# A change to a kernel

A Trainium2 kernel in raw Bass. Each change is traced through the code before it is run; then its result is given, and at the end why.

## The inputs

From the reference program:

~~~python
kernel_name = 'mk_hybrid_d1_jaxref_r8_6378d1'
~~~

The reference program's inputs, by name, type and shape:

~~~text
L0_attn_a_x: float32 [2, 1024, 512]
L0_attn_a_bv_q: float32 [4, 128]
L0_attn_a_bv_k: float32 [4, 128]
L0_attn_a_bv_v: float32 [4, 128]
L0_attn_b_Wqkv: float32 [512, 544]
L0_attn_b_Wo: float32 [512, 512]
L0_ffn_weight: float32 [512, 512]
L0_ffn_bias: float32 [512]
L0_ffn_gate_w: float32 [8, 512]
L0_ffn_in_channel_scale: float32 [8, 512]
L0_ffn_out_channel_scale: float32 [8, 512]
~~~

## The kernel

This version passes the check below. Parts that the changes do not touch are left out, as marked.

~~~python
from contextlib import ExitStack
import numpy as np
import concourse.bass as bass
import concourse.mybir as mybir
F32 = mybir.dt.float32
F32R = mybir.dt.float32r
BF16 = mybir.dt.bfloat16
ALU = mybir.AluOpType
ACT = mybir.ActivationFunctionType
AX = mybir.AxisListType
B, T, D = 2, 1024, 512
P = 128
NT = T // P
KT = D // P
CH = 512
NC = T // CH
# ... lines 17 to 32 stand in the diff
    def add(who, kind, *args):
        count[who] += 1
        units.append(dict(kind=kind, args=args, who=who, order=count[who], k=len(units), slot=len(units) % NPAIR))
        return units[-1]
    stages = {}
    for b in range(B):
        s = []
        for h in range(HA):
            for c in range(NC):
                for i in range(0, TPC * (c + 1), 2):
# ... lines 43 to 49 stand in the diff
    return units, stages
def ffn_units(add):
    s = [add("dve", "logits"), add("act", "rT")]
    for c in range(NC):
        s += [add("dve", "ins", c, kp) for kp in range(KT // 2)]
        s += [add("dve", "out", t) for t in range(TPC * c, TPC * c + TPC)]
    return s
# ... lines 57 to 63 stand in the diff
        main = [(half, kt) for half in range(2) for kt in range(qt + 1)]
        ahead = max_units(qt + 2) + [("unit", "mt", qt + 2)] if qt + 2 < NT else []
        if qt == 0:
# ... lines 67 to 73 stand in the diff
            waiting.append((qt, half, kt))
# ... lines 75 to 81 left out
    ev = put_off(ev)
# ... lines 83 to 108 left out
def build(nc, x_in, bv_q, bv_k, bv_v, wqkv_in, wo_in, w_in, bias_in, gate_in, ics_in, ocs_in, cq_in, ramp_in, out):
    units, stages = plan_units()
    with ExitStack() as ctx:
        def sb(name, shape, dt=F32):
            return ctx.enter_context(nc.sbuf_tensor(name, shape, dt))
        def psum(name, shape, dt=F32):
            return ctx.enter_context(nc.psum_tensor(name, shape, dt))
# ... lines 116 to 138 stand in the diff
        ones1 = sb("ones1", [1, P])
# ... lines 140 to 142 left out
        negtriT = sb("negtriT", [P, P], BF16)
# ... lines 144 to 149 left out
        lsub = sb("lsub", [P, NT, E])
        lexp = sb("lexp", [P, NT, E])
# ... lines 152 to 163 stand in the diff
            v = work[:, at:at + n]
            if len(shape) > 1:
                v = v.rearrange(f"p ({' '.join(names)}) -> p {' '.join(names)}", **dict(zip(names[1:], shape[1:])))
            return v
# ... lines 168 to 175 left out
        at = 2 * KT * D
        bv, hard, bsg, bdf, bnd = (area(at + 3 * P * i, 3, P)[0:HA] for i in range(5))
        at += 15 * P
        qks = area(at, P)[0:HA]
# ... lines 180 to 196 stand in the diff
        x_loaded = [sem(f"x_loaded{i}") for i in range(NT // 2)]
# ... lines 198 to 203 stand in the diff
        setup_pe = sem("setup_pe")
        setup_out = sem("setup_out")
        sign_ready = sem("sign_ready")
        pads_ready = sem("pads_ready")
        filled = sem("filled")
        act_took = sem("act_took")
        dve_took = sem("dve_took")
# ... lines 211 to 221 left out
        av_done = sem("av_done")
# ... lines 223 to 235 stand in the diff
        ot_ready = sem("ot_ready")
        rec_ready = sem("rec_ready")
# ... lines 238 to 240 left out
        def took_at(u):
            return took[u["who"]], u["order"]
        def pairs_of(b, stage, kind):
            s = stages[b, stage]
            us = [e[1] if isinstance(e, tuple) else e for e in s if not isinstance(e, tuple) or e[0] == "unit"]
            return [u for u in us if u["kind"] == kind]
        exp_units = {(b,) + u["args"]: u for b in range(B) for u in pairs_of(b, "attn_b", "exp")}
        mt_units = {(b,) + u["args"]: u for b in range(B) for u in pairs_of(b, "attn_b", "mt")}
        ot_units = {(b,) + u["args"]: u for b in range(B) for u in pairs_of(b, "attn_b", "ot")}
# ... lines 250 to 255 stand in the diff
            return b * PV_PER + qt * (qt + 1) + half * (qt + 1) + kt
        def diag_widths(c, i):
            return max(i * P - c * CH, 0)
        @block.sync
        def _(eng):
            xv = x_in.rearrange("b (t p) d -> b p t d", p=P)
            ov = out.rearrange("b (t p) d -> b p t d", p=P)
            for b in range(B):
                for t in range(0, NT, 2):
# ... lines 265 to 275 stand in the diff
            for done in stored:
                eng.wait_ge(done, 16 * B)
        @block.gpsimd
        def _(eng):
# ... lines 280 to 282 left out
            eng.memset(negtriT[:, :], 0.0).then_inc(const_ready, 1)
# ... lines 284 to 286 left out
            eng.affine_select(out=ident[:, :], in_=ident[:, :], compare_op=ALU.not_equal, fill=1.0,
                              base=0, pattern=[[-1, P]], channel_multiplier=1).then_inc(const_ready, 1)
            eng.affine_select(out=sel[:, :, :], in_=sel[:, :, :], compare_op=ALU.not_equal, fill=1.0,
                              base=0, pattern=[[-1, HA], [0, P]], channel_multiplier=1).then_inc(const_ready, 1)
            eng.affine_select(out=negtri[:, :], in_=negtri[:, :], compare_op=ALU.is_ge, fill=NEG,
                              base=0, pattern=[[-1, P]], channel_multiplier=1).then_inc(const_ready, 1)
            eng.affine_select(out=negtriT[:, :], in_=negtriT[:, :], compare_op=ALU.is_ge, fill=NEG,
# ... lines 294 to 312 stand in the diff
                    n = LN * b + l
                    eng.wait_ge(ln_var, n + 1)
                    eng.tensor_tensor(rstd[:, :], ve[:, :], neghalf[:, :], ALU.pow).then_inc(ln_rstd, 1)
                    if l == 0:
                        eng.wait_ge(setup_out, 2)
                        for t in range(NT):
                            eng.wait_ge(xn_ready, n * NT + t + 1)
                            eng.tensor_tensor(va[:, t, :], xn[:, t, :], vbc[:, :], ALU.mult).then_inc(va_ready, 1)
# ... lines 321 to 334 left out
                    if l in (1, 3):
                        f = 2 * b + l // 2
                        for t in range(NT):
                            eng.wait_ge(xn_ready, n * NT + t + 1)
                            if f == 0 and t == 0:
# ... lines 340 to 350 stand in the diff
            eng.dma_start(bv[:, 0, :], bv_q).then_inc(bind_loaded, 16)
            eng.dma_start(bv[:, 1, :], bv_k).then_inc(bind_loaded, 16)
# ... lines 353 to 364 stand in the diff
            def turn_in(n):
                for t in range(NT):
                    eng.wait_ge(xn_turned, n * NT + t + 1)
                    eng.activation(xnT[:, :, t * P:(t + 1) * P],
                                   aux[t % 2][:, :].rearrange("p (k q) -> p k q", k=KT), ACT.Copy
# ... lines 370 to 381 stand in the diff
                        m = 2 * c + kp
                        eng.wait_ge(dve_took, u["order"])
                        if c >= 1 and kp == 0:
                            eng.wait_ge(filled, pairs_of(b, stage, "out")[TPC * c - 1]["k"] + 1)
                        eng.activation(h_hi[:, 2 * kp:2 * kp + 2, :], hf[:, m % 2, :, :], ACT.Copy
                                       ).then_inc(hi_ready, 1)
                    if u["kind"] == "out":
                        t = u["args"][0]
                        eng.wait_ge(filled, u["k"] + 1)
# ... lines 391 to 393 left out
            for b in range(B):
# ... lines 395 to 409 left out
                turn_in(LN * b + 1)
# ... lines 411 to 423 stand in the diff
                for n, u in enumerate(exp_list[b]):
                    eng.wait_ge(filled, u["k"] + 1)
                    if n >= NPB:
                        qt, half, kt, _ = exp_list[b][n - NPB]["args"]
                        eng.wait_ge(pv_done, pv_index(b, qt, half, kt) + 1)
                    eng.activation(pb[:, n % NPB, :, :], pair[u["slot"]][:, :, :], ACT.Exp).then_inc(act_took, 1)
# ... lines 430 to 432 left out
        def _(eng):
            def room(u):
                if u["k"] >= NPAIR:
                    eng.wait_ge(*took_at(units[u["k"] - NPAIR]))
# ... lines 437 to 445 left out
            def ffn(b, stage, f):
                n = LN * b + (1 if stage == "ffn0" else 3)
                for u in stages[b, stage]:
                    room(u)
                    bank = pair[u["slot"]]
                    if u["kind"] == "logits":
                        for t in range(NT):
                            eng.wait_ge(xnT_ready, n * NT + t + 1)
                            for kt in range(KT):
# ... lines 455 to 476 stand in the diff
                                            start=(m == 0), stop=(m == len(parts) - 1))
                    mm.then_inc(filled, 1)
            eng.wait_ge(const_ready, 11)
            eng.wait_ge(bind_step, 7)
            eng.transpose(aux[0][:, 0:HA], qks[:, :], ident[0:HA, 0:HA]).then_inc(setup_pe, 1)
# ... lines 482 to 488 stand in the diff
            mm.then_inc(setup_pe, 1)
            eng.wait_ge(sign_ready, 1)
            for kt in range(KT):
                for o in range(KT):
                    mm = eng.transpose(pair[1 + kt // 2][:, kt % 2, o * P:(o + 1) * P], wsg[:, o, kt * P:(kt + 1) * P],
                                       ident[:, :])
                mm.then_inc(setup_pe, 1)
            eng.wait_ge(setup_out, 4 + KT)
            for b in range(B):
# ... lines 498 to 515 left out
                for u in us:
# ... lines 517 to 524 left out
                    mm.then_inc(filled, 1)
                    if i0 + 2 == TPC * (c + 1) and m >= 1:
                        weigh(m - 1)
                weigh(HA * NC - 1)
                turn(LN * b + 1)
# ... lines 530 to 536 stand in the diff
                    if u["kind"] == "v":
                        for t in range(NT):
                            for kt in range(KT):
# ... lines 540 to 551 stand in the diff
                eng.wait_ge(*took_at(pairs_of(b, "qkv", "v")[-1]))
                for e in stages[b, "attn_b"]:
                    if e[0] == "pv":
                        _, qt, half, kt = e
# ... lines 556 to 566 stand in the diff
                        mm.then_inc(pv_done, 1)
                        continue
                    u = e[1]
# ... lines 570 to 582 stand in the diff
                            for i in range(2):
                                mm = eng.matmul(bank[:, i, w - P:w], identb[:, :], negtri[:, :], start=False, stop=True)
                    elif u["kind"] == "mt":
                        qt = u["args"][0]
                        if qt < TPC:
                            eng.wait_ge(*took_at(max_last[b, qt]))
                        else:
# ... lines 590 to 611 stand in the diff
                        eng.wait_ge(*took_at(ot_units[b, qt, 1]))
                        for kt in range(KT):
                            mm = eng.transpose(bank[:, 0, kt * P:(kt + 1) * P], att[:, qt % 2, kt * P:(kt + 1) * P],
                                               ident[:, :])
                    else:
                        qt = u["args"][0]
                        eng.wait_ge(*took_at(tt_units[b, qt]))
# ... lines 619 to 625 left out
        def _(eng):
# ... lines 627 to 643 left out
            eng.tensor_copy(wqk[:, :], aux[0][:, 0:HA]).then_inc(setup_out, 1)
# ... lines 645 to 647 left out
            eng.tensor_copy(bias_bc[:, :], pair[0][:, 0, :]).then_inc(setup_out, 1)
            eng.tensor_copy(gateT[:, :, :], pair[0][:, 1, 0:KT * E].rearrange("p (k e) -> p k e", e=E)
                            ).then_inc(setup_out, 1)
# ... lines 651 to 656 stand in the diff
                    eng.bn_stats(st[:, t, :], x[:, t, :]).then_inc(ln_stats, 1)
# ... lines 658 to 661 left out
                eng.tensor_scalar(ve[:, :], mv[:, :, 1], EPS, None, ALU.add).then_inc(ln_var, 1)
                eng.wait_ge(ln_rstd, n + 1)
                for t in range(NT):
                    eng.tensor_scalar(xn[:, t, :], x[:, t, :], mv[:, t, 0:1], rstd[:, t:t + 1],
                                      ALU.subtract, ALU.mult).then_inc(xn_ready, 1)
            def ffn(b, stage, f):
                for u in stages[b, stage]:
                    bank = pair[u["slot"]]
                    if u["kind"] == "logits":
# ... lines 671 to 687 stand in the diff
                        eng.wait_ge(filled, u["k"] + 1)
# ... lines 689 to 691 left out
                        eng.tensor_tensor(hf[:, m % 2, :, :], bank[:, :, :],
                                          xnT[:, 2 * kp:2 * kp + 2, c * CH:(c + 1) * CH], ALU.mult
                                          ).then_inc(dve_took, 1)
# ... lines 695 to 707 left out
            for b in range(B):
# ... lines 709 to 719 left out
                norm(LN * b + 1, lambda t: eng.wait_ge(xa_added, (b + 1) * HA * NC))
                ffn(b, "ffn0", 2 * b)
# ... lines 722 to 734 stand in the diff
                        if kt == qt:
                            n = (b * NT + qt) * 2 + half
                            eng.wait_ge(pv_done, pv_index(b, qt, half, kt) + 1)
                            if qt > 0:
                                eng.wait_ge(filled, ot_units[b, qt - 1, half]["k"] + 1)
                            eng.tensor_copy(otS[:, half, :], aux[half][:, :]).then_inc(ot_ready, 1)
                        continue
                    u = e[1]
                    bank = pair[u["slot"]]
                    if u["kind"] == "exp":
# ... lines 745 to 759 stand in the diff
                                eng.tensor_tensor(nmx[:, qt % 2, :], mx[:, qt % 2, 0, :], mx[:, qt % 2, 1, :], ALU.min
                                                  ).then_inc(max_ready, 1)
# ... lines 762 to 778 stand in the diff
                        eng.tensor_copy(attT[:, qt % 2, :], bank[:, 0, :]).then_inc(dve_took, 1)
                    elif u["kind"] == "wo":
                        qt = u["args"][0]
# ... lines 782 to 799 stand in the diff
# ... lines 800 to 804 left out
    cq, ramp = constants()
    arrays["slope_rows_dram"], arrays["position_rows_dram"] = cq, ramp
    args = [nc.dram_tensor(n, a.shape, mybir.dt.from_np(a.dtype), kind="ExternalInput").ap() for n, a in arrays.items()]
# ... lines 808 to 811 left out
~~~

## The check

Each version is built for the chip and then run in the instruction-level simulator with its race detector on. The run must end, and the outputs must be finite and agree with the reference within bounds. A version can fail by a data race, a semaphore race, a deadlock, NaN or inf, wrong values, a read of memory that it has not written, or a refusal by the build. The simulator fills memory that was never written with NaN and refuses most reads of bytes that still belong to an earlier tile.

## Change 1, to the kernel above

~~~diff
--- before.py
+++ after.py
@@ -17,16 +17,20 @@
 TPC = CH // P
 HA = 4
 HB, DH = 32, 16
-QD = 4
-G = HB // QD
-QR = P // QD
+HP = P // 2
+G = HB // 2
+GQ = 4
+QR = 32
 E = 8
 EPS = 1e-5
 NEG = -1e30
-R_OFF, R_SLOPE, R_MAX = DH, DH + 1, DH + 2
+R_SLOPE, R_OFF, R_MAX = 3 * DH, 3 * DH + 2, 3 * DH + 4
+ROWS = R_MAX + 2
+NQS = 3
+RS = 64
 NPAIR = 3
 NPB = 6
-WORK = G * T + P * (NT * (NT + 1) // 2) + NPB * 2 * CH
+WORK = 2 * HA * T + 4 * TPC * CH
 LAG = 2
 def plan_units():
     units, count = [], {"act": 0, "dve": 0}
@@ -43,7 +47,8 @@
                     s.append(add("act", "sig", h, c, i))
         stages[b, "attn_a"] = s
         stages[b, "ffn0"] = ffn_units(add)
-        s = [add("dve", "q", g) for g in range(G)] + [add("act", "k"), add("act", "v")]
+        s = [add("dve", "q", 0, 0), add("dve", "q", 0, 1), add("act", "k"), add("act", "v"),
+             add("dve", "q", 1, 0), add("dve", "q", 1, 1)]
         stages[b, "qkv"] = s
         stages[b, "attn_b"] = softmax_events(add)
         stages[b, "ffn1"] = ffn_units(add)
@@ -57,7 +62,7 @@
 def softmax_events(add):
     ev = []
     def max_units(qt):
-        return [("unit", "max", qt, c, g, jp) for c in range(qt // TPC + 1) for g in range(G) for jp in range(2)]
+        return [("unit", "max", qt, c, g) for c in range(qt // TPC + 1) for g in range(G)]
     first = max_units(0) + [("unit", "mt", 0)] + max_units(1) + [("unit", "mt", 1)]
     waiting = []
     for qt in range(NT):
@@ -67,7 +72,7 @@
             ev += first
         done = 0
         for n, (half, kt) in enumerate(main):
-            ev += [("unit", "exp", qt, half, kt, jp) for jp in range(2)]
+            ev += [("unit", "exp", qt, half, kt, gp) for gp in range(2)]
             upto = len(ahead) * (n + 1) // len(main)
             ev += ahead[done:upto]
             done = upto
@@ -116,23 +121,31 @@
         def sem(name):
             return ctx.enter_context(nc.semaphore(name))
         x = sb("x", [P, NT, D])
-        xn = sb("xn", [P, NT, D])
         xnT = sb("xnT", [P, KT, T])
-        work = sb("work", [P, WORK])
-        h_hi = sb("h_hi", [P, KT, CH], F32R)
-        h_lo = sb("h_lo", [P, KT, CH], F32R)
+        h_split = sb("h_split", [P, 2, KT, CH], F32R)
+        h_hi, h_lo = h_split[:, 0, :, :], h_split[:, 1, :, :]
+        with nc.sbuf_tensor("xn", [P, NT, D], F32) as xn:
+            pass
+        qT_hi = sb("qT_hi", [P, KT, T], F32R)
+        qT_lo = h_split[:, :, :, :].rearrange("p a k n -> p (a k n)").rearrange("p (k t) -> p k t", t=T)
+        with nc.sbuf_tensor("work", [P, WORK], F32) as work:
+            pass
+        qs = sb("qs", [P, NQS, G, 2 * P], F32R)
+        kst_all = sb("kst_all", [P, P * (NT * (NT + 1) // 2)], F32R)
+        pb = sb("pb", [P, NPB, 2, CH])
+        qs_words = qs[:, :, :, :].bitcast(F32)
         wqkv = sb("wqkv", [P, KT, HB * DH + 2 * DH])
-        wq = sb("wq", [P, KT, G, QD, QR])
-        wk = sb("wk", [P, KT, QD, QR])
+        wk = sb("wk", [P, KT, 2, HP])
         wo = sb("wo", [P, KT, D])
         wT = sb("wT", [P, KT, D], F32R)
-        ics = sb("ics", [E, D])
-        ocs = sb("ocs", [E, D])
+        narrow = sb("narrow", [P, T + 2 * D], F32R)
+        rT = narrow[0:RS, 0:T]
+        scales = narrow[0:RS, T:T + 2 * D].rearrange("r (a n) -> r a n", a=2)
         gateT = sb("gateT", [P, KT, E])
         bias_bc = sb("bias_bc", [P, D])
         vbc = sb("vbc", [P, D])
         wqk = sb("wqk", [P, HA])
-        cq = sb("cq", [P, G, P])
+        cq = narrow[RS:RS + 8, :].rearrange("r (g q) -> r g q", q=P)
         ramp = sb("ramp", [P, T])
         alpha = sb("alpha", [HA, 3])
         alpham = sb("alpham", [HA, 3])
@@ -152,12 +165,14 @@
         lsum = sb("lsum", [P, NT])
         lrec = sb("lrec", [P, NT])
         rt = sb("rt", [P, NT, E])
-        rT = sb("rT", [E, T])
+        rt_hi = sb("rt_hi", [P, NT, E], F32R)
+        rstk = sb("rstk", [P, NT, RS])
         vb = sb("vb", [P, NT, QR])
         mx = sb("mx", [P, 2, 2, HB])
         nmx = sb("nmx", [P, 2, HB])
-        mT = sb("mT", [HB, 2, P])
-        rec = sb("rec", [P, 2, G // 2, QD])
+        mT_hi = sb("mT_hi", [HB, 2, P], F32R)
+        mT_lo = sb("mT_lo", [HB, 2, P], F32R)
+        rec = sb("rec", [P, 2, HB // 2])
         def area(at, *shape):
             n = int(np.prod(shape))
             names = "abcd"[:len(shape)]
@@ -180,17 +195,17 @@
         sel = area(at + P, HA, P)[0:HA]
         gate = area(at + P + D, D)[0:E]
         bias1 = area(at + P + 2 * D, D)[0:1]
-        qstk = area(0, G, T)
-        kst_at = [G * T + P * (q * (q + 1) // 2) for q in range(NT)]
-        kst = [work[:, kst_at[q]:kst_at[q] + P * (q + 1)] for q in range(NT)]
-        at = G * T + P * (NT * (NT + 1) // 2)
-        pb = area(at, NPB, 2, CH)
-        at += NPB * 2 * CH
-        otS = xn[:, 0:2, :]
-        attT = xn[:, 2:4, :]
-        att = xn[:, 6:8, :]
-        kraw = xn[:, 4:6, :].rearrange("p a b -> p (a b)")
-        assert at == WORK
+        scale_raw = area(at + P + 3 * D, 2, D)[0:RS]
+        scale_lo = area(at + P + 5 * D, 2, D)[0:RS]
+        at += 2 * D
+        cq_raw = area(at + P + 5 * D, G, P)[RS:RS + 8]
+        assert at + P + 5 * D + G * P <= WORK
+        kst_at = [P * (q * (q + 1) // 2) for q in range(NT)]
+        kst = [kst_all[:, kst_at[q]:kst_at[q] + P * (q + 1)] for q in range(NT)]
+        keys = pb[:, 0, :, :].rearrange("p a b -> p (a b)")
+        otS = xnT[:, 0, :].rearrange("p (a b) -> p a b", a=2)
+        attT = xnT[:, 1, :].rearrange("p (a b) -> p a b", a=2)
+        att = xnT[:, 2, :].rearrange("p (a b) -> p a b", a=2)
         pair = [psum(f"pair{i}", [P, 2, CH]) for i in range(NPAIR)]
         aux = [psum(f"aux{i}", [P, CH]) for i in range(2)]
         w_in_sem = sem("w_in_sem")
@@ -198,6 +213,10 @@
         bind_loaded = sem("bind_loaded")
         small_loaded = sem("small_loaded")
         big_loaded = sem("big_loaded")
+        scales_loaded = sem("scales_loaded")
+        cq_loaded = sem("cq_loaded")
+        cq_ready = sem("cq_ready")
+        scales_step = sem("scales_step")
         stored = [sem(f"stored{i}") for i in range(NT // 2)]
         const_ready = sem("const_ready")
         bind_step = sem("bind_step")
@@ -223,13 +242,18 @@
         xa_added = sem("xa_added")
         biased = sem("biased")
         soft_step = sem("soft_step")
+        rt_split = sem("rt_split")
         exp_ready = sem("exp_ready")
         hi_ready = sem("hi_ready")
         lo_ready = sem("lo_ready")
         os_ready = sem("os_ready")
         xf_added = sem("xf_added")
+        keys_step = sem("keys_step")
+        qT_split = sem("qT_split")
         kst_ready = sem("kst_ready")
-        max_part = sem("max_part")
+        fixed_moved = sem("fixed_moved")
+        stack_moved = [sem(f"stack_moved{i}") for i in range(NT // 2)]
+        max_split = sem("max_split")
         max_ready = sem("max_ready")
         max_moved = [sem(f"max_moved{i}") for i in range(2)]
         pv_done = sem("pv_done")
@@ -250,6 +274,7 @@
         tt_units = {(b,) + u["args"]: u for b in range(B) for u in pairs_of(b, "attn_b", "tt")}
         wo_units = {(b,) + u["args"]: u for b in range(B) for u in pairs_of(b, "attn_b", "wo")}
         max_last = {(b, u["args"][0]): u for b in range(B) for u in pairs_of(b, "attn_b", "max")}
+        exp_last = {(b, u["args"][0]): u for b in range(B) for u in pairs_of(b, "attn_b", "exp")}
         exp_list = {b: pairs_of(b, "attn_b", "exp") for b in range(B)}
         PV_PER = sum(2 * (q + 1) for q in range(NT))
         def pv_index(b, qt, half, kt):
@@ -265,11 +290,39 @@
                     if b > 0:
                         eng.wait_ge(stored[t // 2], 16 * b)
                     eng.dma_start(x[:, t:t + 2, :], xv[b, :, t:t + 2, :]).then_inc(x_loaded[t // 2], 16)
+                eng.wait_ge(xf_added, (2 * b + 1) * NT)
+                if b == 0:
+                    eng.wait_ge(cq_ready, 1)
+                for n in range(NQS):
+                    for j in range(2):
+                        r = j * HP + R_SLOPE
+                        for a in range(2):
+                            eng.dma_start(qs_words[r:r + 4, n, :, a * P:(a + 1) * P],
+                                          cq[4 * j:4 * j + 4, :, :].bitcast(F32)).then_inc(fixed_moved, 16)
+                def move_stack(a):
+                    if a % 2 == 0:
+                        for u in pairs_of(b, "qkv", "q")[a:a + 2]:
+                            eng.wait_ge(*took_at(u))
+                    if a >= NQS:
+                        eng.wait_ge(filled, exp_last[b, 2 * (a - NQS) + 1]["k"] + 1)
+                    for hh in range(8):
+                        for part, q in enumerate((qT_hi, qT_lo, qT_hi)):
+                            r = hh % 2 * HP + part * DH
+                            g = hh // 2 * GQ
+                            eng.dma_start(qs_words[r:r + DH, a % NQS, g:g + GQ, :],
+                                          q[hh * DH:(hh + 1) * DH, :, a * 2 * P:(a + 1) * 2 * P].bitcast(F32)
+                                          ).then_inc(stack_moved[a], 16)
+                for a in range(NQS):
+                    move_stack(a)
                 for qt in range(NT):
+                    if qt == 2:
+                        move_stack(NQS)
                     eng.wait_ge(*took_at(mt_units[b, qt]))
-                    for j in range(QD):
-                        eng.dma_start(qstk[j * QR + R_MAX:j * QR + R_MAX + 1, :, qt * P:(qt + 1) * P],
-                                      mT[j * G:(j + 1) * G, qt % 2, :]).then_inc(max_moved[qt % 2], 16)
+                    for j in range(2):
+                        for n, m in enumerate((mT_hi, mT_lo)):
+                            r = j * HP + R_MAX + n
+                            eng.dma_start(qs_words[r:r + 1, qt // 2 % NQS, :, qt % 2 * P:(qt % 2 + 1) * P],
+                                          m[j * G:(j + 1) * G, qt % 2, :].bitcast(F32)).then_inc(max_moved[qt % 2], 16)
                 for t in range(0, NT, 2):
                     eng.wait_ge(xf_added, (2 * b + 1) * NT + t + 2)
                     eng.dma_start(ov[b, :, t:t + 2, :], x[:, t:t + 2, :]).then_inc(stored[t // 2], 16)
@@ -294,19 +347,17 @@
                               base=0, pattern=[[1, P]], channel_multiplier=-1).then_inc(const_ready, 1)
             eng.wait_ge(const_ready, 10)
             eng.tensor_copy(identb[:, :], ident[:, :]).then_inc(const_ready, 1)
-            eng.memset(wq[:, :, :, :, :], 0.0).then_inc(pads_ready, 1)
+            eng.memset(rstk[:, :, :], 0.0).then_inc(pads_ready, 1)
             eng.memset(wk[:, :, :, :], 0.0).then_inc(pads_ready, 1)
             eng.memset(vb[:, :, :], 0.0).then_inc(pads_ready, 1)
             eng.wait_ge(pads_ready, 3)
             eng.memset(vb[:, :, DH:DH + 1], 1.0).then_inc(pads_ready, 1)
+            eng.memset(scale_raw, 0.0).then_inc(pads_ready, 1)
             def pad_weights():
-                eng.wait_ge(big_loaded, 64)
-                for kt in range(KT):
-                    eng.tensor_copy(wq[:, kt, :, :, 0:DH],
-                                    wqkv[:, kt, 0:HB * DH].rearrange("p (g j d) -> p g j d", g=G, j=QD)
-                                    ).then_inc(pads_ready, 1)
-                    for j in range(QD):
-                        eng.tensor_copy(wk[:, kt, j, 0:DH], wqkv[:, kt, HB * DH:HB * DH + DH]
+                eng.wait_ge(big_loaded, 16 * 11)
+                for j in range(2):
+                    for part in range(3):
+                        eng.tensor_copy(wk[:, :, j, part * DH:(part + 1) * DH], wqkv[:, :, HB * DH:HB * DH + DH]
                                         ).then_inc(pads_ready, 1)
             for b in range(B):
                 for l in range(LN):
@@ -340,11 +391,10 @@
                                 eng.wait_ge(setup_out, 3)
                             eng.tensor_tensor(x[:, t, :], x[:, t, :], bias_bc[:, :], ALU.add).then_inc(biased, 1)
                     if l == 2:
-                        eng.wait_ge(*took_at(pairs_of(b, "qkv", "k")[0]))
-                        eng.wait_ge(big_loaded, 64)
+                        eng.wait_ge(keys_step, 4 * b + 4)
                         for q in range(NT):
                             n_k = P * (q + 1)
-                            eng.tensor_tensor(kst[q], kraw[:, 0:n_k], ramp[:, T - n_k:T], ALU.add
+                            eng.tensor_tensor(kst[q], keys[:, 0:n_k], ramp[:, T - n_k:T], ALU.add
                                               ).then_inc(kst_ready, 1)
         @block.scalar
         def _(eng):
@@ -353,12 +403,21 @@
             eng.dma_start(bv[:, 2, :], bv_v).then_inc(bind_loaded, 16)
             eng.dma_start(gate[:, :], gate_in).then_inc(small_loaded, 16)
             eng.dma_start(bias1[:, :], bias_in.rearrange("(a n) -> a n", a=1)).then_inc(small_loaded, 16)
-            eng.dma_start(ics[:, :], ics_in).then_inc(small_loaded, 16)
-            eng.dma_start(ocs[:, :], ocs_in).then_inc(small_loaded, 16)
+            eng.wait_ge(pads_ready, 5)
+            for r in (0, E, QR, QR + E):
+                eng.dma_start(scale_raw[r:r + E, 0, :], ics_in).then_inc(scales_loaded, 16)
+                eng.dma_start(scale_raw[r:r + E, 1, :], ocs_in).then_inc(scales_loaded, 16)
+            eng.dma_start(cq_raw, cq_in).then_inc(cq_loaded, 16)
             eng.dma_start(wraw, w_in.rearrange("(o p) h -> p o h", p=P)).then_inc(w_in_sem, 16)
-            eng.dma_start(wqkv[:, :, :], wqkv_in.rearrange("(k p) n -> p k n", p=P)).then_inc(big_loaded, 16)
+            for kt in range(KT):
+                for half in range(2):
+                    w = wqkv[:, kt, 0:HB * DH].rearrange("p (m h n) -> p m h n", m=KT, h=2)
+                    eng.dma_start(w[:, :, half, :],
+                                  wqkv_in[kt * P:(kt + 1) * P, half * D // 2:(half + 1) * D // 2]
+                                  .rearrange("p (m n) -> p m n", m=KT)).then_inc(big_loaded, 16)
+            eng.dma_start(wqkv[:, :, HB * DH:], wqkv_in.rearrange("(k p) n -> p k n", p=P)[:, :, HB * DH:]
+                          ).then_inc(big_loaded, 16)
             eng.dma_start(wo[:, :, :], wo_in.rearrange("(k p) n -> p k n", p=P)).then_inc(big_loaded, 16)
-            eng.dma_start(cq[:, :, :], cq_in).then_inc(big_loaded, 16)
             eng.dma_start(ramp[:, :], ramp_in).then_inc(big_loaded, 16)
             eng.wait_ge(w_in_sem, 16)
             eng.activation(wsg, wraw, ACT.Sign).then_inc(sign_ready, 1)
@@ -370,12 +429,12 @@
                                    ).then_inc(xnT_ready, 1)
             def ffn(b, stage, f):
                 s = stages[b, stage]
-                eng.wait_ge(soft_step, 4 * f + 2)
+                eng.wait_ge(soft_step, 6 * f + 2)
                 eng.activation(lexp[:, :, :], lsub[:, :, :], ACT.Exp).then_inc(exp_ready, 1)
                 for u in s:
                     if u["kind"] == "rT":
                         eng.wait_ge(filled, u["k"] + 1)
-                        eng.activation(rT[:, :], pair[u["slot"]][0:E, :, :].rearrange("p a b -> p (a b)"), ACT.Copy
+                        eng.activation(rT, pair[u["slot"]][0:RS, :, :].rearrange("p a b -> p (a b)"), ACT.Copy
                                        ).then_inc(act_took, 1)
                     if u["kind"] == "ins":
                         c, kp = u["args"]
@@ -411,13 +470,17 @@
                 ffn(b, "ffn0", 2 * b)
                 turn_in(LN * b + 2)
                 for u in stages[b, "qkv"]:
+                    if u["kind"] == "q":
+                        c, kp = u["args"]
+                        eng.wait_ge(filled, u["k"] + 1)
+                        eng.activation(qT_hi[:, 2 * kp:2 * kp + 2, c * CH:(c + 1) * CH], pair[u["slot"]][:, :, :],
+                                       ACT.Copy).then_inc(qT_split, 1)
                     if u["kind"] == "k":
                         eng.wait_ge(filled, u["k"] + 1)
-                        eng.activation(kraw, pair[u["slot"]][:, :, :].rearrange("p a b -> p (a b)"), ACT.Copy,
+                        eng.activation(keys, pair[u["slot"]][:, :, :].rearrange("p a b -> p (a b)"), ACT.Copy,
                                        scale=float(DH) ** -0.5).then_inc(act_took, 1)
                     if u["kind"] == "v":
                         eng.wait_ge(filled, u["k"] + 1)
-                        eng.wait_ge(pads_ready, 4)
                         eng.activation(vb[:, :, 0:DH],
                                        pair[u["slot"]][:, 0, 0:NT * DH].rearrange("p (t d) -> p t d", d=DH),
                                        ACT.Copy).then_inc(act_took, 1)
@@ -455,22 +518,22 @@
                                 mm = eng.matmul(bank[:, 0, t * E:(t + 1) * E], xnT[:, kt, t * P:(t + 1) * P],
                                                 gateT[:, kt, :], start=(kt == 0), stop=(kt == KT - 1))
                     elif u["kind"] == "rT":
-                        eng.wait_ge(soft_step, 4 * f + 4)
+                        eng.wait_ge(soft_step, 6 * f + 6)
                         for t in range(NT):
-                            mm = eng.transpose(bank[0:E, t // TPC, t % TPC * P:(t % TPC + 1) * P], rt[:, t, :],
+                            mm = eng.transpose(bank[0:RS, t // TPC, t % TPC * P:(t % TPC + 1) * P], rstk[:, t, :],
                                                ident[:, :])
                     elif u["kind"] == "ins":
                         c, kp = u["args"]
                         eng.wait_ge(*took_at(pairs_of(b, stage, "rT")[0]))
                         for i in range(2):
                             k = 2 * kp + i
-                            mm = eng.matmul(bank[:, i, :], ics[:, k * P:(k + 1) * P], rT[:, c * CH:(c + 1) * CH],
+                            mm = eng.matmul(bank[:, i, :], scales[:, 0, k * P:(k + 1) * P], rT[:, c * CH:(c + 1) * CH],
                                             start=True, stop=True)
                     else:
                         t = u["args"][0]
                         c = t // TPC
                         eng.wait_ge(lo_ready, f * FFN_IN + 2 * c + 2)
-                        eng.matmul(bank[:, 1, :], rT[:, t * P:(t + 1) * P], ocs[:, :], start=True, stop=True)
+                        eng.matmul(bank[:, 1, :], rT[:, t * P:(t + 1) * P], scales[:, 1, :], start=True, stop=True)
                         parts = [(h, kt) for h in (h_hi, h_lo) for kt in range(KT)]
                         for m, (h, kt) in enumerate(parts):
                             mm = eng.matmul(bank[:, 0, :], h[:, kt, t % TPC * P:(t % TPC + 1) * P], wT[:, kt, :],
@@ -482,7 +545,7 @@
             for h in range(HA):
                 mm = eng.matmul(aux[1][:, h * P:(h + 1) * P], sel[:, h, :], bnd[:, 2, :], start=True, stop=True)
             mm.then_inc(setup_pe, 1)
-            eng.wait_ge(small_loaded, 64)
+            eng.wait_ge(small_loaded, 32)
             eng.matmul(pair[0][:, 0, :], ones1[:, :], bias1[:, :], start=True, stop=True).then_inc(setup_pe, 1)
             for kt in range(KT):
                 mm = eng.transpose(pair[0][:, 1, kt * E:(kt + 1) * E], gate[:, kt * P:(kt + 1) * P], ident[0:E, 0:E])
@@ -530,7 +593,7 @@
                 ffn(b, "ffn0", 2 * b)
                 turn(LN * b + 2)
                 eng.wait_ge(xnT_ready, (LN * b + 3) * NT)
-                eng.wait_ge(pads_ready, 4 + KT * (1 + QD))
+                eng.wait_ge(pads_ready, 11)
                 for u in stages[b, "qkv"]:
                     room(u)
                     bank = pair[u["slot"]]
@@ -540,12 +603,18 @@
                                 mm = eng.matmul(bank[:, 0, t * DH:(t + 1) * DH], xnT[:, kt, t * P:(t + 1) * P],
                                                 wqkv[:, kt, HB * DH + DH:HB * DH + 2 * DH],
                                                 start=(kt == 0), stop=(kt == KT - 1))
-                    else:
+                    elif u["kind"] == "k":
                         for c in range(NC):
                             for kt in range(KT):
-                                w = wq[:, kt, u["args"][0], :, :] if u["kind"] == "q" else wk[:, kt, :, :]
-                                mm = eng.matmul(bank[:, c, :], w.rearrange("p j d -> p (j d)"),
+                                mm = eng.matmul(bank[:, c, :], wk[:, kt, :, :].rearrange("p j d -> p (j d)"),
                                                 xnT[:, kt, c * CH:(c + 1) * CH],
+                                                start=(kt == 0), stop=(kt == KT - 1))
+                    else:
+                        c, kp = u["args"]
+                        for i in range(2):
+                            m = (2 * kp + i) * P
+                            for kt in range(KT):
+                                mm = eng.matmul(bank[:, i, :], wqkv[:, kt, m:m + P], xnT[:, kt, c * CH:(c + 1) * CH],
                                                 start=(kt == 0), stop=(kt == KT - 1))
                     mm.then_inc(filled, 1)
                 eng.wait_ge(*took_at(pairs_of(b, "qkv", "q")[-1]))
@@ -556,11 +625,11 @@
                         n = pv_index(b, qt, half, kt)
                         if kt == 0 and qt * 2 + half >= 2:
                             eng.wait_ge(ot_ready, (b * NT + qt) * 2 + half - 1)
-                        for jp in range(2):
-                            u = exp_units[b, qt, half, kt, jp]
+                        for gp in range(2):
+                            u = exp_units[b, qt, half, kt, gp]
                             eng.wait_ge(act_took, u["order"])
                             for i in range(2):
-                                j = 2 * jp + i
+                                j = 2 * gp + i
                                 mm = eng.matmul(aux[half][j * QR:(j + 1) * QR, :], vb[:, kt, :],
                                                 pb[:, exp_list[b].index(u) % NPB, i, :], start=(kt == 0), stop=(kt == qt),
                                                 tile_position=(0, j * QR))
@@ -570,13 +639,16 @@
                     bank = pair[u["slot"]]
                     room(u)
                     if u["kind"] == "max":
-                        qt, c, g, jp = u["args"]
+                        qt, c, g = u["args"]
                         w = min(CH, (qt + 1) * P - c * CH)
                         diag = c == qt // TPC
                         eng.wait_ge(kst_ready, b * NT + qt + 1)
+                        eng.wait_ge(fixed_moved, 16 * 4 * NQS * (b + 1))
+                        eng.wait_ge(stack_moved[qt // 2], 16 * 24 * (b + 1))
                         for i in range(2):
-                            r = (2 * jp + i) * QR
-                            mm = eng.matmul(bank[:, i, 0:w], qstk[r:r + R_MAX, g, qt * P:(qt + 1) * P],
+                            r = i * HP
+                            mm = eng.matmul(bank[:, i, 0:w],
+                                            qs[r:r + R_MAX, qt // 2 % NQS, g, qt % 2 * P:(qt % 2 + 1) * P],
                                             kst[qt][r:r + R_MAX, c * CH:c * CH + w], start=True, stop=not diag,
                                             tile_position=(r, 0))
                         if diag:
@@ -590,22 +662,23 @@
                             eng.wait_ge(max_ready, b * (NT - TPC) + qt - TPC + 1)
                         mm = eng.transpose(bank[0:HB, 0, 0:P], nmx[:, qt % 2, :], ident[:, :])
                     elif u["kind"] == "exp":
-                        qt, half, kt, jp = u["args"]
-                        eng.wait_ge(max_moved[qt % 2], 16 * QD * ((b * NT + qt) // 2 + 1))
+                        qt, half, kt, gp = u["args"]
+                        g = (2 * half + gp) * GQ
+                        eng.wait_ge(max_moved[qt % 2], 16 * 4 * ((b * NT + qt) // 2 + 1))
                         for i in range(2):
-                            r = (2 * jp + i) * QR
-                            mm = eng.matmul(bank[:, i, :], kst[qt][r:r + R_MAX + 1, kt * P:(kt + 1) * P],
-                                            qstk[r:r + R_MAX + 1, 4 * half:4 * half + 4, qt * P:(qt + 1) * P],
+                            r = i * HP
+                            mm = eng.matmul(bank[:, i, :], kst[qt][r:r + ROWS, kt * P:(kt + 1) * P],
+                                            qs[r:r + ROWS, qt // 2 % NQS, g:g + GQ, qt % 2 * P:(qt % 2 + 1) * P],
                                             start=True, stop=kt < qt, tile_position=(r, 0))
                         if kt == qt:
                             for i in range(2):
                                 mm = eng.matmul(bank[:, i, :], identb[:, :],
-                                                negtriT[:, :].unsqueeze(1).to_broadcast([P, G // 2, P]),
+                                                negtriT[:, :].unsqueeze(1).to_broadcast([P, GQ, P]),
                                                 start=False, stop=True)
                     elif u["kind"] == "ot":
                         qt, half = u["args"]
                         eng.wait_ge(ot_ready, (b * NT + qt) * 2 + half + 1)
-                        for g in range(G // 2):
+                        for g in range(GQ):
                             mm = eng.transpose(bank[:, 0, g * P:(g + 1) * P], otS[:, half, g * P:(g + 1) * P], ident[:, :])
                     elif u["kind"] == "tt":
                         qt = u["args"][0]
@@ -651,6 +724,15 @@
             for kt in range(KT):
                 eng.wait_ge(setup_pe, 5 + kt)
                 eng.tensor_copy(wT[:, kt, :], pair[1 + kt // 2][:, kt % 2, :]).then_inc(setup_out, 1)
+            eng.wait_ge(scales_loaded, 128)
+            eng.tensor_copy(scales[:, :, :], scale_raw).then_inc(scales_step, 1)
+            eng.wait_ge(cq_loaded, 16)
+            eng.tensor_copy(cq[:, :, :], cq_raw).then_inc(cq_ready, 1)
+            eng.wait_ge(scales_step, 1)
+            eng.tensor_tensor(scale_lo[QR:RS], scale_raw[QR:RS], scales[QR:RS, :, :].bitcast(F32), ALU.subtract
+                              ).then_inc(scales_step, 1)
+            eng.wait_ge(scales_step, 2)
+            eng.tensor_copy(scales[QR:RS, :, :], scale_lo[QR:RS]).then_inc(scales_step, 1)
             def norm(n, ready):
                 for t in range(NT):
                     ready(t)
@@ -671,17 +753,26 @@
                         lg = bank[:, 0, 0:NT * E].rearrange("p (t e) -> p t e", e=E)
                         eng.wait_ge(filled, u["k"] + 1)
                         eng.tensor_reduce(lmax[:, :], lg, AX.X, ALU.max).then_inc(soft_step, 1)
-                        eng.wait_ge(soft_step, 4 * f + 1)
+                        eng.wait_ge(soft_step, 6 * f + 1)
                         eng.tensor_tensor(lsub[:, :, :], lg, lmax[:, :].unsqueeze(2).to_broadcast([P, NT, E]),
                                           ALU.subtract).then_inc(soft_step, 1)
-                        eng.wait_ge(soft_step, 4 * f + 2)
+                        eng.wait_ge(soft_step, 6 * f + 2)
                         eng.wait_ge(exp_ready, f + 1)
                         eng.tensor_reduce(lsum[:, :], lexp[:, :, :], AX.X, ALU.add).then_inc(dve_took, 1)
                         eng.wait_ge(dve_took, u["order"])
                         eng.reciprocal(lrec[:, :], lsum[:, :]).then_inc(soft_step, 1)
-                        eng.wait_ge(soft_step, 4 * f + 3)
+                        eng.wait_ge(soft_step, 6 * f + 3)
                         eng.tensor_tensor(rt[:, :, :], lexp[:, :, :], lrec[:, :].unsqueeze(2).to_broadcast([P, NT, E]),
                                           ALU.mult).then_inc(soft_step, 1)
+                        eng.wait_ge(soft_step, 6 * f + 4)
+                        eng.tensor_copy(rt_hi[:, :, :], rt[:, :, :]).then_inc(rt_split, 1)
+                        eng.wait_ge(rt_split, f + 1)
+                        places = rstk[:, :, :].rearrange("p t (a e) -> p t a e", a=2)
+                        both = [P, NT, 2, E]
+                        hi = rt_hi[:, :, :].bitcast(F32).unsqueeze(2).to_broadcast(both)
+                        eng.tensor_copy(places[:, :, :, 0:E], hi).then_inc(soft_step, 1)
+                        eng.tensor_tensor(places[:, :, :, E:2 * E], rt[:, :, :].unsqueeze(2).to_broadcast(both), hi,
+                                          ALU.subtract).then_inc(soft_step, 1)
                     if u["kind"] == "ins":
                         c, kp = u["args"]
                         m = 2 * c + kp
@@ -722,13 +813,18 @@
                 norm(LN * b + 2, lambda t: eng.wait_ge(xf_added, 2 * b * NT + t + 1))
                 for u in stages[b, "qkv"]:
                     if u["kind"] == "q":
-                        g = u["args"][0]
-                        eng.wait_ge(filled, u["k"] + 1)
-                        eng.wait_ge(big_loaded, 64)
-                        eng.tensor_tensor(qstk[:, g, :].rearrange("p (t q) -> p t q", q=P),
-                                          pair[u["slot"]][:, :, :].rearrange("p a (t q) -> p (a t) q", q=P),
-                                          cq[:, g, :].unsqueeze(1).to_broadcast([P, NT, P]), ALU.add
+                        c, kp = u["args"]
+                        eng.wait_ge(qT_split, 4 * b + 2 * c + kp + 1)
+                        eng.tensor_tensor(qT_lo[:, 2 * kp:2 * kp + 2, c * CH:(c + 1) * CH], pair[u["slot"]][:, :, :],
+                                          qT_hi[:, 2 * kp:2 * kp + 2, c * CH:(c + 1) * CH].bitcast(F32), ALU.subtract
                                           ).then_inc(dve_took, 1)
+                    if u["kind"] == "k":
+                        eng.wait_ge(*took_at(u))
+                        for n, r in enumerate((QR, HP + QR)):
+                            eng.tensor_copy(kst[NT - 1][r:r + DH, :], keys[r:r + DH, :]).then_inc(keys_step, 1)
+                            eng.wait_ge(keys_step, 4 * b + 2 * n + 1)
+                            eng.tensor_tensor(keys[r:r + DH, :], keys[r:r + DH, :], kst[NT - 1][r:r + DH, :].bitcast(F32),
+                                              ALU.subtract).then_inc(keys_step, 1)
                 for e in stages[b, "attn_b"]:
                     if e[0] == "pv":
                         _, qt, half, kt = e
@@ -745,15 +841,15 @@
                         continue
                     eng.wait_ge(filled, u["k"] + 1)
                     if u["kind"] == "max":
-                        qt, c, g, jp = u["args"]
+                        qt, c, g = u["args"]
                         w = min(CH, (qt + 1) * P - c * CH)
                         o = mx[:, qt % 2, c, :] if qt >= TPC else nmx[:, qt % 2, :]
-                        if qt < TPC and qt >= 2 and g == 0 and jp == 0:
+                        if qt < TPC and qt >= 2 and g == 0:
                             eng.wait_ge(filled, mt_units[b, qt - 2]["k"] + 1)
-                        o = o.rearrange("p (j g) -> p j g", j=QD)[:, 2 * jp:2 * jp + 2, g]
+                        o = o.rearrange("p (j g) -> p j g", j=2)[:, :, g]
                         ins = eng.tensor_reduce(o, bank[:, :, 0:w], AX.X, ALU.max, negate=True)
                         ins.then_inc(dve_took, 1)
-                        if c == qt // TPC and g == G - 1 and jp == 1:
+                        if c == qt // TPC and g == G - 1:
                             eng.wait_ge(dve_took, u["order"])
                             if qt >= TPC:
                                 eng.wait_ge(filled, mt_units[b, qt - 2]["k"] + 1)
@@ -762,17 +858,19 @@
                     elif u["kind"] == "mt":
                         qt = u["args"][0]
                         if qt >= 2:
-                            eng.wait_ge(max_moved[qt % 2], 16 * QD * ((b * NT + qt) // 2))
-                        eng.tensor_copy(mT[:, qt % 2, :], bank[0:HB, 0, 0:P]).then_inc(dve_took, 1)
+                            eng.wait_ge(max_moved[qt % 2], 16 * 4 * ((b * NT + qt) // 2))
+                        eng.tensor_copy(mT_hi[:, qt % 2, :], bank[0:HB, 0, 0:P]).then_inc(max_split, 1)
+                        eng.wait_ge(max_split, b * NT + qt + 1)
+                        eng.tensor_tensor(mT_lo[:, qt % 2, :], bank[0:HB, 0, 0:P], mT_hi[:, qt % 2, :].bitcast(F32),
+                                          ALU.subtract).then_inc(dve_took, 1)
                     elif u["kind"] == "ot":
                         qt, half = u["args"]
-                        o = bank[:, 0, :].rearrange("p (g j d) -> p g j d", g=G // 2, j=QD)
-                        eng.reciprocal(rec[:, half, :, :].unsqueeze(3), o[:, :, :, DH:DH + 1]).then_inc(rec_ready, 1)
+                        o = bank[:, 0, :].rearrange("p (h d) -> p h d", d=QR)
+                        eng.reciprocal(rec[:, half, :].unsqueeze(2), o[:, :, DH:DH + 1]).then_inc(rec_ready, 1)
                         eng.wait_ge(rec_ready, (b * NT + qt) * 2 + half + 1)
-                        w = G // 2 * QD
-                        dst = att[:, qt % 2, half * w * DH:(half + 1) * w * DH].rearrange("p (g j d) -> p g j d", g=G // 2, j=QD)
-                        eng.tensor_tensor(dst, o[:, :, :, 0:DH],
-                                          rec[:, half, :, :].unsqueeze(3).to_broadcast([P, G // 2, QD, DH]), ALU.mult
+                        eng.tensor_tensor(att[:, qt % 2, half * HB // 2 * DH:(half + 1) * HB // 2 * DH]
+                                          .rearrange("p (h d) -> p h d", d=DH), o[:, :, 0:DH],
+                                          rec[:, half, :].unsqueeze(2).to_broadcast([P, HB // 2, DH]), ALU.mult
                                           ).then_inc(dve_took, 1)
                     elif u["kind"] == "tt":
                         qt = u["args"][0]
@@ -782,18 +880,23 @@
                         eng.tensor_tensor(x[:, qt, :], bank[:, 0, :], x[:, qt, :], ALU.add).then_inc(dve_took, 1)
                 norm(LN * b + 3, lambda t: eng.wait_ge(*took_at(wo_units[b, t])))
                 ffn(b, "ffn1", 2 * b + 1)
+def split12(v):
+    hi = (((v.view(np.uint32) + np.uint32(0x800)) >> np.uint32(12)) << np.uint32(12)).view(np.float32)
+    return hi, v - hi
 def constants():
     base = 2.0 ** (-2.0 ** (-(np.log2(HB) - 3)))
-    slope = (base ** np.arange(1, HB + 1, dtype=np.float64)).astype(np.float32).astype(np.float64)
-    cq = np.zeros((P, G, P), np.float32)
+    slope = (base ** np.arange(1, HB + 1, dtype=np.float64)).astype(np.float32)
+    cq = np.zeros((8, G, P), np.float32)
+    for j in range(2):
+        for g in range(G):
+            half, gp, g4 = g // 8, g // 4 % 2, g % 4
+            s = slope[16 * half + 4 * g4 + 2 * gp + j]
+            cq[4 * j, g, :], cq[4 * j + 1, g, :] = split12(np.full(P, s, np.float32))
+            cq[4 * j + 2, g, :], cq[4 * j + 3, g, :] = split12((-s.astype(np.float64) * np.arange(P)).astype(np.float32))
     ramp = np.zeros((P, T), np.float32)
-    for j in range(QD):
-        for g in range(G):
-            cq[j * QR + R_OFF, g, :] = -slope[QD * g + j] * np.arange(P)
-            cq[j * QR + R_SLOPE, g, :] = slope[QD * g + j]
-        ramp[j * QR + R_OFF, :] = 1.0
-        ramp[j * QR + R_SLOPE, :] = np.arange(T) - (T - P)
-        ramp[j * QR + R_MAX, :] = 1.0
+    for j in range(2):
+        ramp[j * HP + R_SLOPE:j * HP + R_OFF, :] = np.arange(T) - (T - P)
+        ramp[j * HP + R_OFF:j * HP + ROWS, :] = 1.0
     return cq, ramp
 _INS = ["L0_attn_a_x", "L0_attn_a_bv_q", "L0_attn_a_bv_k", "L0_attn_a_bv_v", "L0_attn_b_Wqkv", "L0_attn_b_Wo",
         "L0_ffn_weight", "L0_ffn_bias", "L0_ffn_gate_w", "L0_ffn_in_channel_scale", "L0_ffn_out_channel_scale"]
~~~

### Trace

1. Hunks in order.
   - Constants: rows R_SLOPE=48, R_OFF=50, R_MAX=52, ROWS=54; NQS=3, RS=64; WORK = 8192+8192 = 16384 words.
   - Units: q becomes (c, kp) with k and v in the middle; max is (qt, c, g); exp is (qt, half, kt, gp).
   - Buffers: `h_split` also holds `qT_lo`; `qT_hi` takes the place of `xn`; `qs` and `kst_all` take the place of `work`, followed by `pb`; `narrow` holds rT, scales and cq; rstk, rt_hi, mT_hi and mT_lo are new.
   - Views: scale_raw, scale_lo, cq_raw; `keys` is `pb[:, 0]`; otS, attT and att are in xnT.
   - New semaphores: scales, cq, keys, fixed, stack and the splits.
   - Sync: fixed-row and stack DMAs, max rows in hi and lo.
   - Pool: pads, and kst from keys. ACT: loads, qT_hi, keys. PE: F32R matmuls on 64-row tiles. DVE: scale split, rstk, qT_lo, key split, mT split, output division. Host: constants.

2. Aliased space. `xn` is 8·512·4 = 16384 B and `qT_hi` is 4·1024·4 = 16384 B. `work` is 65536 B; after it is freed, `qs` takes 49152 B, `kst_all` 18432 B (ending at 67584) and `pb` 24576 B. So `pb` lies beyond `work`, and nothing of attn_a touches it. `narrow` has 2048 words; cq needs 16·128 = 2048 in partitions 64–71, and rT and scales use partitions 0–63. These are disjoint.

3. Are the setup views disjoint? Relative to the old `at`: sel P..P+D, gate to P+2D, bias1 to P+3D, scale_raw to P+5D, scale_lo to P+7D, and after `at += 2 * D` cq_raw starts at P+7D. They are disjoint, and the assert bounds the end. `scale_raw` is zeroed before the DMAs by `eng.wait_ge(pads_ready, 5)`, so rows 16–31 and 48–63 are defined when `scales` is copied.

4. Counts. big_loaded: 8 + 1 + wo + ramp = 11, and the wait is 16*11. pads_ready: 3+1+1+6 = 11, which matches. small_loaded has two DMAs, 32. scales_loaded has eight, 128. fixed_moved: 3·2·2 = 12 DMAs, 192 = 16*4*3 per b. stack_moved: 8·3 = 24 DMAs. max_moved: 4 per qt, 64. soft_step: lmax, lsub, lrec, rt and two more make 6 per f. All agree.

5. Do heads match constants? Column m·128+half·64+n of wqkv is head 16·half+4m+n//16. The stack puts hh at j = hh%2, g = (hh//2)·4+m; the host gives slope[16·half+4·g4+2·gp+j]. For hh=7, m=3: j=1, g=15, head 31 on both sides. The output places j=2·gp+i at row 32j and g4 at column block g4, so transposed h = 4·g4+j, head 16·half+h. This is correct.

6. Do the key rows work? wk repeats K in rows 0–47. Rows 32–47 and 96–111 are reduced to K minus its rounded value, against q hi, lo, hi. keys_step waits are 4b+1 and 4b+3, and Pool waits 4b+4: each is met by the preceding DVE increment. The ramp sum gives position k−128q, exact integers, and rows 50–53 are 1.

7. Can slot reuse deadlock? `move_stack(3)` refills slot 0 at qt=2, waiting for the last exp of qt=1. That exp needs max_moved for qt=1, already issued by sync. In between, mt(2) and mt(3) need only the moves of qt 0 and 1. exp of qt=2 comes later on PE. No cycle appears; lines 83–108 (`put_off`) are left out and are not guessed at.

8. Is qT_hi or qT_lo overwritten while DMAs read it? norm(3) and ffn1 come after wo of qt=7, and PE has by then waited `stack_moved[qt // 2]` for index 3. xnT's new tenants are written by DVE only after PE filled units that follow the qkv matmuls, which read xnT in order on PE. Both close.

9. Who still reads `keys` when `pb[:, 0]` gets its first exponential? Pool reads it in
   `eng.tensor_tensor(kst[q], keys[:, 0:n_k], ramp[:, T - n_k:T], ALU.add).then_inc(kst_ready, 1)` for q = 0..7, with n_k = 128 up to 1024. ACT's first exp, n=0, writes `pb[:, n % NPB, :, :]` = `pb[:, 0, :, :]`, the same 1024 words. Its waits are `filled, u["k"] + 1` only, since n < NPB skips pv_done.

10. What does that filled value imply? PE's order in attn_b is max(0), mt(0), max(1), mt(1), then exp(0,0,0,0). The max units wait `kst_ready, b * NT + qt + 1`, that is 1 and 2 for b=0. The exp branch waits max_moved only, and `room` waits for the taker of an earlier unit, ACT or DVE. Sync's chain carries xf_added, cq_ready, q's takes and mt's take; none carries kst_ready beyond 2. DVE's max, mt and q branches wait on filled, qT_split, its own semaphores and max_moved. So at ACT's first exp only kst_ready ≥ 2 is established.

11. Can another line raise this? In the scalar block, the qkv loop ends with v's activation and the next printed lines are the exp loop, with no gap. The first wait for kst_ready ≥ 3 is in max(2), which `softmax_events` appends after both gp units of exp(0, half 0, kt 0). Pool's reads for q = 2..7 are therefore unordered with ACT's write of slot 0. Before the change kraw was `xn[:, 4:6]`, apart from `pb`, so two ready keys sufficed.

12. How likely in time? Pool has 4608 elements per partition to add, at about 2.6 cycles each by the Trainium skill's GPSIMD reference, near 10 µs. The 32 max matmul pairs with DVE reductions and the max-row DMAs take time too, so which finishes first is not fixed. The skill's overview page says engines run independently unless a semaphore joins them. If ACT came first, the later kst would hold exponentials instead of keys. For b=1 the same gap recurs: only kst_ready ≥ 10 is known.

13. Remaining places. DVE's writes start at partitions 32 and 96, 64 for cq; PE's row tiles 0 and 64 write separate banks `bank[:, 0]` and `bank[:, 1]`. The max and exp operands are both F32R. mT is reused only after max_moved. Nothing here fails.

14. Weighing: arithmetic, counts and slot rotation hold. The one open place is `keys` in `pb[:, 0]`, read by Pool up to q=7 and overwritten by ACT after only two kst_ready increments are known. A race detector working from semaphore order should report it at the first exp of b=0. The forecast is a data race; wrong values would be only its consequence.

Verdict before the run: it fails with a data race (chance of passing: 9 in 100).

### Result

The version failed with a data race.

~~~text
RaceCondition: Single-core race (core 0)
WRITE(pb) without proper synchronization with prior op READ(pb) which is Pool instruction #86, but this WRITE is only synchronized with Pool instructions through #80.
Prior Instruction I-541 :  PL TensorTensor out=[dt.float32r@kst_all_set+3584:[[4608, 128], [1, 1024]]] in=[dt.float32@pb_set:[[6144, 128], [1, 1024]], dt.float32@ramp_set:[[1024, 128], [1, 1024]]] op=AluOpType.add  update:S[kst_ready]++1
Current Instruction I-887 : ACT Activation wait:S[filled]>=79 out=[dt.float32@pb_set:[[6144, 128], [1, 1024]]] in=[dt.float32@pair0_set:[[1024, 128], [1, 1024]], 0, 1, 0] func=ActivationFunctionType.Exp  update:S[act_took]++1
~~~

## Trying a fix

Steps 9 to 11 found this fault. Instruction #86, I-541, is the q = 7 addition reading all 1024 words of `keys`; #80 is q = 1, the second `kst_ready` step. I-887 is the first exponential. A wait for all NT steps before the exp loop is missing.

~~~diff
--- before.py
+++ after.py
@@ -485,4 +485,5 @@
                                        pair[u["slot"]][:, 0, 0:NT * DH].rearrange("p (t d) -> p t d", d=DH),
                                        ACT.Copy).then_inc(act_took, 1)
+                eng.wait_ge(kst_ready, (b + 1) * NT)
                 for n, u in enumerate(exp_list[b]):
                     eng.wait_ge(filled, u["k"] + 1)
~~~

ACT now writes slot 0 only after all eight Pool reads of `keys`, in each batch. Pool's additions wait for `keys_step`, which needs ACT's earlier copy of the keys and DVE's split but no exponential, so no cycle appears. Increments of the next batch follow the counted ones on Pool, so the count is safe. The main risk is a second race later in the run or wrong values, which this early stop would have hidden. Chance of passing: 83 in 100.

The patched version passed the check.

The run confirms that waiting for all eight `kst_ready` steps of a batch orders slot 0's first exponential after the Pool reads, and it shows no second fault that the check can find; the patched version was not run on a chip. It cures the fault, with no more order than `keys` in slot 0 needs. It gives up the overlap of the first exponentials with Pool's additions for q = 2 to 7.

## Why change 1 failed

The rule, from the message and the code: a write to an address needs a semaphore chain, direct or through other engines, from each earlier read of it by another engine. Before the change `kraw` lay in `xn`, apart from `pb`, so the exponentials needed no such chain.

A chip is exposed too: the Trainium skill's architecture page says engines run independently unless a semaphore joins them. A late Pool add would then read exponentials as keys. Whether the timing does so was not run.

The trace in hindsight. The forecast of a data race was right. Steps 9 to 11 decided it, and they hold.

The recounts agree: 11 `big_loaded` DMAs, 11 `pads_ready`, 192 for `fixed_moved` in each batch, 64 per `max_moved` step, 4608 elements per partition in the adds.

Step 7 leaves `put_off` open because its lines are left out. Step 12's timing is an estimate that the verdict does not need. The patched version, which keeps the slot rotation, counts and head order, settles the point that step 7 left open, for the simulator only.

To carry over. When a change moves an intermediate into a slot of a rotating buffer, list every reader of the intermediate and check that the slot's first new writer is ordered after all of them, by its own wait or through a chain of waits. A wait on another engine that covers only the first few reads, here `kst_ready` up to 2 of 8, is not enough.
